# A change to a kernel

A Trainium2 kernel in Tile for eight cores. Each change is traced through the code before it is run; then its result is given, and at the end why.

## The reference

~~~python
import numpy as np
import jax
import jax.numpy as jnp
def _softmax(x, axis=-1):
    return jax.nn.softmax(x, axis=axis)
def _gelu(x):
    return jax.nn.gelu(x, approximate=True)
def _silu(x):
    return jax.nn.silu(x)
def _sigmoid(x):
    return jax.nn.sigmoid(x)
def _layernorm(x, axis=-1, eps=1e-05):
    m = jnp.mean(x, axis=axis, keepdims=True)
    v = jnp.var(x, axis=axis, keepdims=True)
    return (x - m) / jnp.sqrt(v + eps)
def _scatter_add(tgt, idx, src, axis=0):
    return tgt.at[idx].add(src)
def _segment_sum(src, seg, n):
    return jax.ops.segment_sum(src, seg, n)
kernel_name = 'mk_adaln_d1_jaxref_r4_58890e'
def setup_float32(seed: int=0):
    np.random.seed(seed)
    _w = jnp.asarray
    def _L0_attn_setup():
        import jax, jax.numpy as jnp
        import numpy as np
        B, T, EMB, HEADS = (4, 512, 256, 16)
        CHUNK = EMB // HEADS
        key = jax.random.key(0)
        kx, kq, kk, kv, ku = jax.random.split(key, 5)
        s = CHUNK ** (-0.5)
        return {'x': jax.random.normal(kx, (B, T, EMB), jnp.float32), 'Wq': jax.random.normal(kq, (CHUNK, CHUNK), jnp.float32) * s, 'Wk': jax.random.normal(kk, (CHUNK, CHUNK), jnp.float32) * s, 'Wv': jax.random.normal(kv, (CHUNK, CHUNK), jnp.float32) * s, 'Wu': jax.random.normal(ku, (EMB, EMB), jnp.float32) * EMB ** (-0.5), 'bu': jnp.zeros((EMB,), jnp.float32)}
    _L0_attn_in = _L0_attn_setup()
    def _L0_ffn_setup():
        import jax, jax.numpy as jnp
        import numpy as np
        E = 16
        K = 4
        NG = 4
        TG = 2
        SCALE = 2.5
        NORM_TOPK = True
        H = 256
        I = 128
        SH_I = I * 2
        B, S = (2, 512)
        key = jax.random.key(0)
        ks = jax.random.split(key, 9)
        def w(k, shape, fan_in):
            return jax.random.normal(k, shape, jnp.float32) * (1.0 / np.sqrt(fan_in))
        return {'hidden_states': jax.random.normal(ks[0], (B, S, H), jnp.float32), 'gate_w': w(ks[1], (E, H), H), 'gate_bias': jnp.zeros((E,), jnp.float32), 'Wg': w(ks[2], (E, I, H), H), 'Wu': w(ks[3], (E, I, H), H), 'Wd': w(ks[4], (E, H, I), I), 'Ws_g': w(ks[5], (SH_I, H), H), 'Ws_u': w(ks[6], (SH_I, H), H), 'Ws_d': w(ks[7], (H, SH_I), SH_I)}
    _L0_ffn_in = _L0_ffn_setup()
    _L0_c = _w((lambda *s: np.random.randn(*s).astype(np.float32) * 0.05)(1, 256))
    _L0_wmod = _w((lambda *s: np.random.randn(*s).astype(np.float32) * 0.05)(256, 6 * 256) * 256 ** (-0.5))
    _d = {'L0_attn_x': _L0_attn_in['x'], 'L0_attn_Wq': _L0_attn_in['Wq'], 'L0_attn_Wk': _L0_attn_in['Wk'], 'L0_attn_Wv': _L0_attn_in['Wv'], 'L0_attn_Wu': _L0_attn_in['Wu'], 'L0_attn_bu': _L0_attn_in['bu'], 'L0_ffn_gate_w': _L0_ffn_in['gate_w'], 'L0_ffn_gate_bias': _L0_ffn_in['gate_bias'], 'L0_ffn_Wg': _L0_ffn_in['Wg'], 'L0_ffn_Wu': _L0_ffn_in['Wu'], 'L0_ffn_Wd': _L0_ffn_in['Wd'], 'L0_ffn_Ws_g': _L0_ffn_in['Ws_g'], 'L0_ffn_Ws_u': _L0_ffn_in['Ws_u'], 'L0_ffn_Ws_d': _L0_ffn_in['Ws_d'], 'L0_c': _L0_c, 'L0_wmod': _L0_wmod}
    _x0 = _d['L0_attn_x']
    _d['L0_attn_x'] = jax.random.normal(jax.random.fold_in(jax.random.key(0), 1), (1, 4096, 256), dtype=_x0.dtype)
    del _x0
    return _d
def reference_float32(L0_attn_x, L0_attn_Wq, L0_attn_Wk, L0_attn_Wv, L0_attn_Wu, L0_attn_bu, L0_ffn_gate_w, L0_ffn_gate_bias, L0_ffn_Wg, L0_ffn_Wu, L0_ffn_Wd, L0_ffn_Ws_g, L0_ffn_Ws_u, L0_ffn_Ws_d, L0_c, L0_wmod):
    def _L0_attn_ref(x, Wq, Wk, Wv, Wu, bu):
        import jax, jax.numpy as jnp
        import numpy as np
        B, T, EMB, HEADS = (4, 512, 256, 16)
        CHUNK = EMB // HEADS
        b, t, d = x.shape
        h = HEADS
        c = d // h
        xh = x.reshape(b, t, h, c)
        scale = d ** (-0.25)
        q = jnp.einsum('bthc,oc->btho', xh, Wq) * scale
        k = jnp.einsum('bthc,oc->btho', xh, Wk) * scale
        v = jnp.einsum('bthc,oc->btho', xh, Wv)
        scores = jnp.einsum('bihc,bjhc->bhij', q, k)
        i = jnp.arange(t)[:, None]
        j = jnp.arange(t)[None, :]
        scores = jnp.where(j > i, -jnp.inf, scores)
        attn = jax.nn.softmax(scores, axis=-1)
        y = jnp.einsum('bhij,bjhc->bihc', attn, v).reshape(b, t, d)
        return y @ Wu.T + bu
    def _L0_ffn_ref(hidden_states, gate_w, gate_bias, Wg, Wu, Wd, Ws_g, Ws_u, Ws_d):
        import jax, jax.numpy as jnp
        import numpy as np
        E = 16
        K = 4
        NG = 4
        TG = 2
        SCALE = 2.5
        NORM_TOPK = True
        H = 256
        I = 128
        SH_I = I * 2
        B, S = (2, 512)
        x = hidden_states
        b, s, h = x.shape
        n = b * s
        xf = x.reshape(n, h)
        logits = xf @ gate_w.T
        scores = jax.nn.sigmoid(logits)
        sfc = scores + gate_bias
        epg = E // NG
        grp = sfc.reshape(n, NG, epg)
        g_scores = jax.lax.top_k(grp, 2)[0].sum(-1)
        _, gidx = jax.lax.top_k(g_scores, TG)
        gmask = jax.nn.one_hot(gidx, NG, dtype=sfc.dtype).sum(1)
        emask = jnp.repeat(gmask, epg, axis=1)
        masked = jnp.where(emask > 0, sfc, -jnp.inf)
        _, topk_idx = jax.lax.top_k(masked, K)
        topk_w = jnp.take_along_axis(scores, topk_idx, axis=1)
        if K > 1 and NORM_TOPK:
            topk_w = topk_w / (topk_w.sum(-1, keepdims=True) + 1e-20)
        topk_w = topk_w * SCALE
        cw = (jax.nn.one_hot(topk_idx, E, dtype=topk_w.dtype) * topk_w[..., None]).sum(1)
        hg = jnp.einsum('nh,eih->nei', xf, Wg)
        hu = jnp.einsum('nh,eih->nei', xf, Wu)
        act = jax.nn.silu(hg) * hu
        y = jnp.einsum('nei,ne,ehi->nh', act, cw, Wd)
        shared = jax.nn.silu(xf @ Ws_g.T) * (xf @ Ws_u.T) @ Ws_d.T
        y = y + shared
        return (x + y.reshape(b, s, h)).astype(hidden_states.dtype)
    x = L0_attn_x
    mod = (_silu(L0_c) @ L0_wmod).reshape(L0_c.shape[0], 6, 1, -1)
    sa, ca, ga, sb, cb, gb = (mod[:, 0], mod[:, 1], mod[:, 2], mod[:, 3], mod[:, 4], mod[:, 5])
    ga = (2 * (ga >= 0) - 1) * jnp.maximum(jnp.abs(ga), 0.25)
    gb = (2 * (gb >= 0) - 1) * jnp.maximum(jnp.abs(gb), 0.25)
    h = _layernorm(x, axis=-1) * (1 + ca) + sa
    x = x + ga * _L0_attn_ref(h, L0_attn_Wq, L0_attn_Wk, L0_attn_Wv, L0_attn_Wu, L0_attn_bu)
    h = _layernorm(x, axis=-1) * (1 + cb) + sb
    x = x + gb * _L0_ffn_ref(h, L0_ffn_gate_w, L0_ffn_gate_bias, L0_ffn_Wg, L0_ffn_Wu, L0_ffn_Wd, L0_ffn_Ws_g, L0_ffn_Ws_u, L0_ffn_Ws_d)
    return x
_drawn_inputs = setup_float32
def setup_float32(seed=0):
    import zlib
    import numpy as np
    out = dict(_drawn_inputs(seed))
    spreads = {'L0_attn_bu': (0.0, 0.1), 'L0_ffn_gate_bias': (0.0, 0.1)}
    factors = {}
    for name, (base, spread) in spreads.items():
        noise = np.random.default_rng([zlib.crc32(name.encode()), seed]).standard_normal(out[name].shape)
        drawn = base * np.exp(spread * noise) if base else spread * noise
        out[name] = jnp.asarray(drawn.astype(out[name].dtype))
    for name, factor in factors.items():
        out[name] = (out[name] * factor).astype(out[name].dtype)
    return out
def setup_inputs():
    return {k: jnp.asarray(v).astype(jnp.bfloat16) for k, v in setup_float32(0).items()}
def reference(**inputs):
    out = reference_float32(**{k: v.astype(jnp.float32) for k, v in inputs.items()})
    return jax.tree.map(lambda v: v.astype(jnp.bfloat16), out)
~~~

## The kernel

This version passes the check below. Parts that the changes do not touch are left out, as marked.

~~~python
from contextlib import ExitStack
import numpy as np
import ml_dtypes
from concourse import mybir, bass
from concourse.libnrt import (
    PhysicalAddress,
    get_dma_mask_from_physical,
    logical_to_physical_core_id,
)
ACT = mybir.ActivationFunctionType
ALU = mybir.AluOpType
AX = mybir.AxisListType
F32 = mybir.dt.float32
BF = mybir.dt.bfloat16
# ... lines 15 to 17 left out
T, D, H, C = 4096, 256, 16, 16
NB = 32
NQ = 512
# ... lines 21 to 26 stand in the diff
    ident = np.eye(128, dtype=np.float32)
    bm = np.zeros((128, 8, 32), np.float32)
    for p in range(128):
# ... lines 30 to 34 left out
    sel = np.zeros((128, 16, 128), np.float32)
    for e in range(16):
        sel[e, e, :] = 1.0
# ... lines 38 to 54 left out
def kernel(tc, ins, outs):
    nc = tc.nc
    V, S, G, P, SP = nc.vector, nc.scalar, nc.gpsimd, nc.tensor, nc.sync
# ... lines 58 to 62 left out
    def bc(ap, shape):
        return ap.to_broadcast(shape)
    with (
        tc.sbuf_pool(name="cst", bufs=1) as cst,
        tc.sbuf_pool(name="wk", bufs=2) as wk,
        tc.sbuf_pool(name="wst", bufs=24) as wst,
        tc.sbuf_pool(name="wks", bufs=3) as wks,
        tc.sbuf_pool(name="w1", bufs=1) as w1,
        tc.sbuf_pool(name="qpool", bufs=8) as qpool,
        tc.sbuf_pool(name="hpool", bufs=1) as hpool,
        tc.sbuf_pool(name="natp", bufs=1) as natp,
    ):
# ... lines 75 to 77 left out
        def tile_x():
            return psx.tile([128, 512], F32, name="side")
        def tile_v():
            return psv.tile([128, 512], F32, name="pv")
# ... lines 82 to 86 left out
        where = {}
# ... lines 88 to 91 left out
        region.enter_context(tc.manual_schedule(engines=ALL))
        if True:
# ... lines 94 to 108 left out
            xq = cst.tile([128, 4, D], BF, name="xq")
# ... lines 110 to 123 left out
            cw = cst.tile([128, 512 + 2048], BF, name="cw")
            S.dma_start(out=cw[:, 0:512], in_=cb_d[:, 0:512])
            ident = cw[:, 0:128]
            bm = cw[:, 128:384]
            rep = cw[:, 384:512]
            sel = cw[:, 512:2560].rearrange("p (e m) -> p e m", e=16)
# ... lines 130 to 166 left out
            def ln_chain(st, n, want_nb=False):
                def nt():
                    return wst.tile([128, 12], F32, name="ln")[:, 0:n]
                R = {}
                d, v, sm_, w, y, yk, t = (nt() for _ in range(7))
                R["mean"], R["r"] = nt(), nt()
                fs = [
                    lambda: V.tensor_tensor(out=d, in0=st[:, :, 1], in1=st[:, :, 4], op=ALU.subtract),
                    lambda: V.tensor_tensor(out=v, in0=st[:, :, 2], in1=st[:, :, 5], op=ALU.add),
                    lambda: V.scalar_tensor_tensor(out=d, in0=d, scalar=64.0, in1=d, op0=ALU.mult, op1=ALU.mult),
                    lambda: V.tensor_tensor(out=sm_, in0=st[:, :, 1], in1=st[:, :, 4], op=ALU.add),
                    lambda: V.scalar_tensor_tensor(out=w, in0=d, scalar=256 * 1e-5, in1=v, op0=ALU.add, op1=ALU.add),
                    lambda: V.tensor_scalar(out=R["mean"], in0=sm_, scalar1=0.5, scalar2=None, op0=ALU.mult),
                    lambda: V.tensor_scalar(
                        out=y.bitcast(I32), in0=w.bitcast(I32), scalar1=-0.5, scalar2=1597463007.0, op0=ALU.mult, op1=ALU.add),
                    lambda: V.tensor_tensor(out=t, in0=y, in1=y, op=ALU.mult),
                    lambda: V.tensor_scalar(out=yk, in0=y, scalar1=-5.0, scalar2=None, op0=ALU.mult),
                    lambda: V.tensor_tensor(out=w, in0=t, in1=w, op=ALU.mult),
                    lambda: V.scalar_tensor_tensor(out=t, in0=w, scalar=-4.2, in1=w, op0=ALU.add, op1=ALU.mult),
                    lambda: V.scalar_tensor_tensor(out=t, in0=t, scalar=7.0, in1=w, op0=ALU.add, op1=ALU.mult),
                    lambda: V.scalar_tensor_tensor(out=R["r"], in0=t, scalar=-7.0, in1=yk, op0=ALU.add, op1=ALU.mult),
                ]
                if want_nb:
                    R["nb"] = nt()
                    fs.append(lambda: V.scalar_tensor_tensor(
                        out=R["nb"], in0=sm_, scalar=-0.5, in1=R["r"], op0=ALU.mult, op1=ALU.mult))
                return fs, R
# ... lines 194 to 208 left out
            st = wk.tile([128, 12, 6], F32, name="st_k")
# ... lines 210 to 229 left out
            mcol = cst.tile([128, 8], F32, name="mcol")
# ... lines 231 to 248 left out
            zt = ztp[:].bitcast(BF)
            zqT = hpool.tile([128, 2, NQ], BF, name="hT")
# ... lines 251 to 259 left out
            for j in range(1, 3):
                S.activation(
                    out=VP[1][:, j, :, 0:16], in_=xp[1][j].rearrange("p (h c) -> p h c", h=16), func=ACT.Identity,
                    scale=rq[:, 5 + j : 6 + j], bias=R0["nb"][:, 5 + j : 6 + j])
# ... lines 264 to 276 left out
            Q = [qpool.tile([128, NQ], BF, name="Q") for _ in range(4)]
# ... lines 278 to 291 left out
            def prep_lists(bi):
                cols = [(pi, j) for pi in batches[bi] for j in range(len(pieces[pi]))]
                n = len(cols)
                stt = wk.tile([128, 12, 6], F32, name="st_k")
# ... lines 296 to 300 left out
                for c, (pi, j) in enumerate(cols):
                    def f(c=c, pi=pi, j=j):
                        last = j == len(pieces[pi]) - 1
                        v_write(pi, j, R["r"][:, c : c + 1], R["mean"][:, c : c + 1])
                        if last:
                            k_dma(pi)
                            ready.add(pi)
# ... lines 308 to 344 left out
            wdT = cst.tile([128, 18, D], BF, name="wdT")
            gwT = cst.tile([128, 2, 16], BF, name="gwT")
# ... lines 347 to 363 left out
            gbI = cst.tile([128, 2, D], BF, name="gbI")
            wuv = cst.tile([128, 4, D], BF, name="wuv")
# ... lines 366 to 380 left out
            def mm_rv():
# ... lines 382 to 384 left out
                for j in range(4):
                    for k in range(2):
                        c0 = 768 + 128 * j
# ... lines 388 to 416 left out
                pm = held["wuv"] = tile_x()
# ... lines 418 to 421 left out
                V.tensor_tensor(out=wuv[:, g, :], in0=held.pop("wuv")[:, 0:256], in1=gaB[:], op=ALU.mult)
# ... lines 423 to 432 left out
            tri = cst.tile([128, 2, 4, 4], F32, name="tri")
            gbh = cst.tile([128, 16], F32, name="gbh")
# ... lines 435 to 449 left out
            q1 = w1.tile([128, 1], F32, name="q1")
# ... lines 451 to 459 left out
            def ev_flag():
                V.tensor_scalar(out=flag[:], in0=held.pop("f")[0:1, 0:1], scalar1=0.5, scalar2=None, op0=ALU.is_gt)
            def guard_load():
                flags.append(nc.values_load(
                    flag[0:1, 0:1], min_val=0, max_val=1,
                    skip_runtime_bounds_check_because="a comparison wrote 0 or 1, and only a branch reads it"))
            def gb_diag():
                router_consts()
                V.memset(gbI[:], 0.0)
                for k in range(2):
                    V.tensor_tensor(out=gbI[:, k, k * 128 : (k + 1) * 128], in0=ident, in1=gbB[:, k * 128 : (k + 1) * 128], op=ALU.mult)
            def fold_wd(j):
# ... lines 472 to 511 stand in the diff
                    while us and us[0] == (off, j0 + n):
                        us.pop(0)
                        n += 1
                    ap = pt[:, j0 : j0 + n, off : off + 16]
                    mk = bc(mask[:].unsqueeze(1), [128, n, 16])
                    if shifted:
                        V.scalar_tensor_tensor(out=ap, in0=ap, scalar=3e38, in1=mk, op0=ALU.min, op1=ALU.mult)
                    else:
# ... lines 520 to 544 stand in the diff
                side.setdefault(ci, []).append(f)
            at(5, late_loads)
            def pair(ci, mm, ev, *a):
                at(ci, lambda: mm(*a))
                at(ci + 1, ev)
# ... lines 550 to 552 left out
            n1 = nch
            pair(n1 + 1, lambda: mm_mod("ga", 512, 256), lambda: clampg(gaB, held.pop("ga")[:, 0:256]))
            at(n1 + 3, lambda: zq_write(1))
# ... lines 556 to 563 left out
            at(n2 + 1, guard_cmp)
            pair(n2 + 3, mm_flag, ev_flag)
            at(n2 + 6, guard_load)
            at(n2 + 2, gb_diag)
            for j in range(9):
                at(n2 + 4 + j, lambda j=j: fold_wd(j))
            def alloc_recv():
                rv_ = cst.tile([128, 32, D], BF, name="XR")
                recv.extend(rv_[:, 8 * t : 8 * t + 8, :] for t in range(4))
            def clear_recv(t):
                V.memset(recv[t].rearrange("p r d -> p (r d)").bitcast(F32), 0.0)
            recv = []
# ... lines 576 to 591 stand in the diff
                    if next(prep, "end") == "end":
                        prepping = False
                        weight_transposes()
                for f in side.get(ci, []):
                    f()
# ... lines 597 to 781 stand in the diff
                tc.psum_pool(name="psb2", bufs=1) as psb,
                tc.sbuf_pool(name="ppt2", bufs=6) as ppt,
            ):
                nmask = natp.tile([128, 1024], F32, name="nmask")[:]
                nmb = cst.tile([128, 2, 1536], BF, name="wmod")[:, 0, 0:1024]
                SP.dma_start(out=nmb, in_=nm_d[bass.ds(pid, 1)].rearrange("o p m -> (o p) m"))
                V.tensor_scalar(out=nmask, in0=nmb, scalar1=-1.0, scalar2=1e30, op0=ALU.add, op1=ALU.mult)
                for g in range(4):
                    for t in range(4):
                        neg = natp.tile([128, 128], BF, name="neg")
                        V.memset(neg[:], 0.0)
                        for hh in range(4):
                            mx = natp.tile([128, 8], F32, name="mx")
                            for i in range(2 * t + 2):
                                sn = psv.tile([128, 512], F32, name="pv")
                                for c in range(4):
                                    pi, jj = where[4 * i + c]
                                    P.matmul(
                                        sn[:, 128 * c : 128 * c + 128],
                                        lhsT=Q[g][32 * hh : 32 * hh + 17, 128 * t : 128 * t + 128],
                                        rhs=KT[pi][32 * hh : 32 * hh + 17, jj, g, :],
                                        start=True, stop=True, tile_position=(32 * hh, 0), skip_group_check=True)
                                if i < 2 * t:
                                    V.tensor_reduce(out=mx[:, i : i + 1], in_=sn[:], axis=AX.X, op=ALU.max)
                                else:
                                    sm_ = wk.tile([128, 16, 32], F32, name="ot")[:].rearrange("p a b -> p (a b)")
                                    j = i - 2 * t
                                    V.tensor_tensor(out=sm_, in0=sn[:], in1=nmask[:, 512 * j : 512 * j + 512], op=ALU.add)
                                    V.tensor_reduce(out=mx[:, i : i + 1], in_=sm_, axis=AX.X, op=ALU.max)
                            m1 = natp.tile([128, 1], F32, name="m1")
                            V.tensor_reduce(out=m1[:], in_=mx[:, 0 : 2 * t + 2], axis=AX.X, op=ALU.max)
                            V.tensor_scalar(out=neg[:, 32 * hh + 16 : 32 * hh + 17], in0=m1[:], scalar1=-1.0, scalar2=None, op0=ALU.mult)
# ... lines 814 to 828 stand in the diff
                rank = arm.logical % 8
                base = arm.logical - rank
                dst = logical_to_physical_core_id(base, arm.node_id_4)
                if rank == 0:
# ... lines 833 to 837 left out
                    for t in range(4):
                        G.tensor_copy(out=recv[t][:, 0, :], in_=fin[t][:])
                        cc.wait_inc(cc.sems[t], total, acquire=[recv[t]])
                else:
                    pa_ = PhysicalAddress.from_phys(dst, node_id=arm.node_id_4)
                    for t in range(4):
                        cc.remote_dma(
                            recv[t][:, rank, :], fin[t][:], remote_sem=cc.sems[t], pid=pa_.pnc, routing_id=pa_.rid,
# ... lines 846 to 849 left out
~~~

## The check

Each version is built for the chip and then run in the instruction-level simulator with its race detector on. The run must end, and the outputs must be finite and agree with the reference within bounds. A version can fail by a data race, a semaphore race, a deadlock, NaN or inf, wrong values, a read of memory that it has not written, or a refusal by the build. The simulator fills memory that was never written with NaN and refuses most reads of bytes that still belong to an earlier tile. Tile gives a tile its slot at its first write; tiles of one tag take their slots in the order in which the code first writes them, while other ready work may be reordered; a deadlock over slots is found when the kernel is built.

## Change 1, to the kernel above

~~~diff
--- before.py
+++ after.py
@@ -21,6 +21,7 @@
 E = 16
 I = 128
 Q_SAFE = 1.05
+STEPS = 3
 def input_shard_spec():
     return {}
 def _consts():
@@ -472,40 +473,62 @@
                 V.tensor_tensor(
                     out=wdT[:, 2 * j : 2 * j + 2, :], in0=wdT[:, 2 * j : 2 * j + 2, :],
                     in1=bc(gbB[:].unsqueeze(1), [128, 2, D]), op=ALU.mult)
-            def width(bk):
-                return NQ - 16 * bk
-            slots = [[0]] + [[bk, 32 - bk] for bk in range(15, 0, -1)]
-            banks = [[(0, s[0], hh)] + [(width(s[0]), bk, hh) for bk in s[1:]] for s in slots for hh in range(4)]
-            halves = [[(0, 16, hh)] for hh in range(4)]
-            gch = [banks[0:3], banks[3:6], banks[6:8] + halves[0:1], halves[1:4]]
-            gch += [banks[i : i + 3] for i in range(8, 62, 3)] + [banks[62:64]]
-            chunks = [(g, ch) for g in range(4) for ch in gch]
-            nch = len(gch)
+            def bank_of(hh, bks, q0, q1):
+                us, off = [], 0
+                for bk in bks:
+                    c0 = max(16 * bk, q0)
+                    us.append((off, c0, q1 - c0, bk, hh))
+                    off += q1 - c0
+                return us
+            def size(bank):
+                return bank[-1][0] + bank[-1][2]
+            def banks_of(lists, q0, q1):
+                return [bank_of(hh, bks, q0, q1) for bks in lists for hh in range(4)]
+            full = banks_of([[0]] + [[bk, 32 - bk] for bk in range(15, 0, -1)], 0, NQ)
+            half = banks_of([[16]], 0, NQ)
+            whole = [full[0:3], full[3:6], full[6:8] + half[0:1], half[1:4]]
+            whole += [full[i : i + 3] for i in range(8, 62, 3)] + [full[62:64]]
+            lo = banks_of([[0, 1, 15], [2, 14, 3, 13], [4, 12, 5, 11], [6, 10, 7, 9]], 0, 256)
+            lo_s = banks_of([[8]], 0, 256)
+            lower = [lo[i : i + 3] for i in range(0, 12, 3)] + [lo[12:14] + lo_s[0:1], lo[14:16] + lo_s[1:2], lo_s[2:4]]
+            hi = banks_of(
+                [[bk, bk + 1] for bk in range(0, 16, 2)]
+                + [[16, 17, 31], [18, 30, 19, 29], [20, 28, 21, 27], [22, 26, 23, 25]], 256, NQ)
+            hi_s = banks_of([[24]], 256, NQ)
+            upper = [hi[i : i + 3] for i in range(0, 45, 3)]
+            upper += [hi[45:47] + hi_s[0:1], hi[47:48] + hi_s[1:2], hi_s[2:4]]
+            parts = [(g, 0, NQ, whole) for g in range(3)] + [(3, 0, 256, lower), (3, 256, NQ, upper)]
+            chunks, first = [], []
+            for pa_i, (g, _, _, chs) in enumerate(parts):
+                first.append(len(chunks))
+                chunks += [(g, ch, pa_i) for ch in chs]
+            first.append(len(chunks))
+            nch = len(whole)
             def units(ch):
-                return [(j, *bk[u]) for u in range(2) for j, bk in enumerate(ch) if u < len(bk)]
+                return [(j, *bk[u]) for u in range(4) for j, bk in enumerate(ch) if u < len(bk)]
             def emit_qk(ci):
-                g, ch = chunks[ci]
+                g, ch, _ = chunks[ci]
                 sc = tile_s(ci)
-                for j, off, bk, hh in units(ch):
+                for j, off, c0, w, bk, hh in units(ch):
                     pi, jj = where[bk]
                     P.matmul(
-                        sc[:, j, off : off + width(bk)],
+                        sc[:, j, off : off + w],
                         lhsT=KT[pi][32 * hh : 32 * hh + 17, jj, g, :],
-                        rhs=Q[g][32 * hh : 32 * hh + 17, 16 * bk : NQ],
+                        rhs=Q[g][32 * hh : 32 * hh + 17, c0 : c0 + w],
                         start=True, stop=True, tile_position=(32 * hh, 0), skip_group_check=True,
                     )
                 return sc
             def emit_exp(ci, sc, shifted=False):
-                g, ch = chunks[ci]
+                g, ch, _ = chunks[ci]
                 pt = ppt.tile([128, 3, 512], BF, name="pt")
-                ws = [bk[-1][0] + width(bk[-1][1]) for bk in ch]
+                ws = [size(bank) for bank in ch]
                 if len(set(ws)) == 1:
                     S.activation(out=pt[:, 0 : len(ch), 0 : ws[0]], in_=sc[:, 0 : len(ch), 0 : ws[0]], func=ACT.Exp)
                 else:
                     assert set(ws[:-1]) == {NQ}
                     a_, b_ = (v[:].rearrange("p a b -> p (a b)")[:, 0 : sum(ws)] for v in (pt, sc))
                     S.activation(out=a_, in_=b_, func=ACT.Exp)
-                us = [(off, j) for j, off, _, _ in units(ch)]
+                us = [(off, j) for j, off, c0, _, bk, _ in units(ch) if c0 == 16 * bk]
                 while us:
                     off, j0 = us.pop(0)
                     n = 1
@@ -520,25 +543,27 @@
                         G.tensor_tensor(out=ap, in0=ap, in1=mk, op=ALU.mult)
                 return pt
             def emit_pv(ci, pt, acc):
-                g, ch = chunks[ci]
-                last = ci % nch == nch - 1
-                for j, off, bk, hh in units(ch):
+                g, ch, part = chunks[ci]
+                last = ci == first[part + 1] - 1
+                for j, off, c0, w, bk, hh in units(ch):
                     pi, jj = where[bk]
                     P.matmul(
-                        acc[32 * hh : 32 * hh + 32, 16 * bk : NQ],
+                        acc[32 * hh : 32 * hh + 32, c0 : c0 + w],
                         lhsT=VP[pi][:, jj, 4 * g + hh, :],
-                        rhs=pt[:, j, off : off + width(bk)],
+                        rhs=pt[:, j, off : off + w],
                         start=(bk == 0), stop=last, tile_position=(0, 32 * hh), skip_group_check=True,
                     )
             On = [qpool.tile([128, NQ], BF, name="Q") for _ in range(4)]
-            def finish_group(acc, on):
-                ot = wk.tile([128, 16, 32], F32, name="ot")
-                V.transpose(ot[:].rearrange("p a b -> p (a b)"), acc[:])
-                rl = wk.tile([128, 16, 1], F32, name="rl")
-                V.reciprocal(out=rl[:], in_=ot[:, :, 16:17])
-                om = wk.tile([128, 16, 32], BF, name="om")
-                V.tensor_tensor(out=om[:], in0=ot[:], in1=bc(rl[:], [128, 16, 32]), op=ALU.mult)
-                V.transpose(on[:], om[:].rearrange("p a b -> p (a b)"))
+            def finish_part(acc, part):
+                g, q0, q1, _ = parts[part]
+                n = (q1 - q0) // 32
+                ot = wk.tile([128, 16, 32], F32, name="ot")[:, 0:n, :]
+                V.transpose(ot.rearrange("p a b -> p (a b)"), acc[:, q0:q1])
+                rl = wk.tile([128, 16, 1], F32, name="rl")[:, 0:n, :]
+                V.reciprocal(out=rl, in_=ot[:, :, 16:17])
+                om = wk.tile([128, 16, 32], BF, name="om")[:, 0:n, :]
+                V.tensor_tensor(out=om, in0=ot, in1=bc(rl, [128, n, 32]), op=ALU.mult)
+                V.transpose(On[g][:, q0:q1], om.rearrange("p a b -> p (a b)"))
             NCH = len(chunks)
             side = {}
             def at(ci, f):
@@ -576,16 +601,144 @@
             at(3 * nch, alloc_recv)
             for t in range(4):
                 at(3 * nch + 2 + 2 * t, lambda t=t: clear_recv(t))
+            x1 = cst.tile([128, 4, D], F32, name="x1")
+            hT = hpool.tile([128, 2, NQ], BF, name="hT")
+            cwT = w1.tile([16, NQ], BF, name="cwT")
+            def run(n, it):
+                for _ in range(n):
+                    if next(it, "end") == "end":
+                        return
+            def before_experts(h, bank):
+                q0 = 256 * h
+                ts = (2 * h, 2 * h + 1)
+                ap = bank()
+                for i, t in enumerate(ts):
+                    P.matmul(ap[:, 256 * i : 256 * i + 256], lhsT=ident, rhs=xq[:, t, :], start=True, stop=False, skip_group_check=True)
+                    for g in range(4):
+                        P.matmul(ap[:, 256 * i : 256 * i + 256], lhsT=On[g][:, t * 128 : (t + 1) * 128], rhs=wuv[:, g, :], start=False, stop=(g == 3), skip_group_check=True)
+                yield "pe"
+                st2 = wk.tile([128, 12, 6], F32, name="st_k")
+                for i in range(2):
+                    V.bn_stats(out=st2[:, i, :], in_=ap[:, 256 * i : 256 * i + 256])
+                yield
+                fs, R2 = ln_chain(st2[:, 0:2, :], 2)
+                for i, f in enumerate(fs):
+                    f()
+                    if i % 3 == 2:
+                        yield
+                z2 = []
+                for i in range(2):
+                    z = wk.tile([128, D], BF, name="z2")
+                    V.tensor_scalar(out=z[:], in0=ap[:, 256 * i : 256 * i + 256], scalar1=R2["mean"][:, i : i + 1], scalar2=R2["r"][:, i : i + 1], op0=ALU.subtract, op1=ALU.mult)
+                    z2.append(z)
+                    yield
+                for i, t in enumerate(ts):
+                    V.tensor_copy(out=x1[:, t, :], in_=ap[:, 256 * i : 256 * i + 256])
+                    yield
+                zt = bank()[:].bitcast(BF)
+                for k in range(2):
+                    for i in range(2):
+                        P.transpose(zt[:, 256 * k + 128 * i : 256 * k + 128 * i + 128], z2[i][:, k * 128 : (k + 1) * 128], ident)
+                yield "pe"
+                for k in range(2):
+                    V.tensor_scalar(out=hT[:, k, q0 : q0 + 256], in0=zt[:, 256 * k : 256 * k + 256], scalar1=mcol[:, 6 + k : 7 + k], scalar2=mcol[:, 4 + k : 5 + k], op0=ALU.mult, op1=ALU.add)
+                    yield
+                lg = bank()
+                for i, t in enumerate(ts):
+                    for k in range(2):
+                        P.matmul(lg[:, i * 16 : i * 16 + 16], lhsT=hT[:, k, t * 128 : (t + 1) * 128], rhs=gwT[:, k, :], start=(k == 0), stop=(k == 1), skip_group_check=True)
+                yield "pe"
+                th4 = wk.tile([128, 2, 16], F32, name="th4")
+                S.activation(out=th4[:], in_=lg[:, 0:32].rearrange("p (t e) -> p t e", t=2), func=ACT.Tanh, scale=0.5)
+                yield "act"
+                sf = wk.tile([128, 2, 16], F32, name="sf")
+                V.scalar_tensor_tensor(out=sf[:], in0=th4[:], scalar=0.5, in1=bc(gbh[:].unsqueeze(1), [128, 2, 16]), op0=ALU.mult, op1=ALU.add)
+                sg = wk.tile([128, 2, 16], F32, name="sg")
+                V.tensor_scalar(out=sg[:], in0=th4[:], scalar1=0.5, scalar2=0.5, op0=ALU.mult, op1=ALU.add)
+                yield
+                s4 = sf[:].rearrange("p t (g a b) -> p (t g) a b", g=4, a=2)
+                t1 = wk.tile([128, 8, 2], F32, name="t1")
+                t2 = wk.tile([128, 8, 2], F32, name="t2")
+                g1 = wk.tile([128, 8], F32, name="g1")
+                g2 = wk.tile([128, 8], F32, name="g2")
+                g3 = wk.tile([128, 8], F32, name="g3")
+                V.tensor_tensor(out=t1[:], in0=s4[:, :, :, 0], in1=s4[:, :, :, 1], op=ALU.max)
+                V.tensor_tensor(out=t2[:], in0=s4[:, :, :, 0], in1=s4[:, :, :, 1], op=ALU.min)
+                yield
+                V.tensor_tensor(out=g1[:], in0=t1[:, :, 0], in1=t1[:, :, 1], op=ALU.max)
+                V.tensor_tensor(out=g2[:], in0=t1[:, :, 0], in1=t1[:, :, 1], op=ALU.min)
+                V.tensor_tensor(out=g3[:], in0=t2[:, :, 0], in1=t2[:, :, 1], op=ALU.max)
+                yield
+                V.tensor_tensor(out=g2[:], in0=g2[:], in1=g3[:], op=ALU.max)
+                V.tensor_tensor(out=g1[:], in0=g1[:], in1=g2[:], op=ALU.add)
+                yield
+                ca_ = wk.tile([128, 8, 4], F32, name="ca_")
+                cb_ = wk.tile([128, 8, 4], F32, name="cb_")
+                gi = g1[:].rearrange("p (t g) -> p t g", t=2)
+                for t in range(2):
+                    a_i = bc(gi[:, t : t + 1, :], [128, 4, 4])
+                    a_j = bc(gi[:, t, :].unsqueeze(2), [128, 4, 4])
+                    V.tensor_tensor(out=ca_[:, 4 * t : 4 * t + 4, :], in0=a_i, in1=a_j, op=ALU.is_ge)
+                    V.tensor_tensor(out=cb_[:, 4 * t : 4 * t + 4, :], in0=a_i, in1=a_j, op=ALU.is_gt)
+                    yield
+                cm = wk.tile([128, 8, 8], F32, name="cm")
+                for j, c_ in enumerate((ca_, cb_)):
+                    V.tensor_tensor(out=cm[:, :, 4 * j : 4 * j + 4].rearrange("p (t j) i -> p t j i", t=2), in0=c_[:].rearrange("p (t j) i -> p t j i", t=2),
+                                    in1=bc(tri[:, j].unsqueeze(1), [128, 2, 4, 4]), op=ALU.mult)
+                yield
+                rk = wk.tile([128, 8, 1], F32, name="rk")
+                V.tensor_reduce(out=rk[:], in_=cm[:], axis=AX.X, op=ALU.add)
+                yield
+                pen = wk.tile([128, 8, 1], F32, name="pen")
+                V.tensor_scalar(out=pen[:], in0=rk[:], scalar1=1.5, scalar2=-1e30, op0=ALU.is_gt, op1=ALU.mult)
+                mf = wk.tile([128, 2, 16], F32, name="mf")
+                V.tensor_tensor(
+                    out=mf[:].rearrange("p t (g a) -> p (t g) a", g=4), in0=sf[:].rearrange("p t (g a) -> p (t g) a", g=4),
+                    in1=bc(pen[:], [128, 8, 4]), op=ALU.add)
+                yield
+                cwt = wk.tile([128, 2, 16], F32, name="cwt")
+                top = wk.tile([128, 2, 8], F32, name="top")
+                mr = wk.tile([128, 2, 16], F32, name="mr")
+                for t in range(2):
+                    V.max(out=top[:, t, :], in_=mf[:, t, :])
+                yield
+                V.memset(top[:, :, 4:8], 3e30)
+                yield
+                for t in range(2):
+                    V.match_replace(out=mr[:, t, :], in_to_replace=top[:, t, :], in_values=mf[:, t, :], imm_value=2e30)
+                yield
+                V.scalar_tensor_tensor(out=cwt[:], in0=mr[:], scalar=1e30, in1=sg[:], op0=ALU.is_gt, op1=ALU.mult)
+                sm = wk.tile([128, 2, 1], F32, name="sm")
+                yield
+                V.tensor_reduce(out=sm[:], in_=cwt[:], axis=AX.X, op=ALU.add)
+                yield
+                V.tensor_scalar(out=sm[:], in0=sm[:], scalar1=1e-20, scalar2=None, op0=ALU.add)
+                yield
+                V.reciprocal(out=sm[:], in_=sm[:])
+                yield
+                cwb = wk.tile([128, 2, 16], BF, name="cwb")
+                V.scalar_tensor_tensor(out=cwb[:], in0=cwt[:], scalar=2.5, in1=bc(sm[:], [128, 2, 16]), op0=ALU.mult, op1=ALU.mult)
+                yield "cw"
+                cp = bank()[:].bitcast(BF)
+                for i in range(2):
+                    P.transpose(cp[0:16, i * 128 : (i + 1) * 128], cwb[:, i, :], ident)
+                yield "pe"
+                V.tensor_copy(out=cwT[:, q0 : q0 + 256], in_=cp[0:16, 0:256])
+            early = before_experts(0, tile_x)
+            f4 = first[4]
+            plan = {2: 1, 3: 2, 4: 2, 5: 2, 6: 3, 8: 1, 9: 2, 10: 1, 11: 1, 12: 4, 13: 4, 14: 4, 15: 4, 16: 4}
+            for d, n in plan.items():
+                at(f4 + d, lambda n=n: run(n, early))
             scs = {0: emit_qk(0), 1: emit_qk(1)}
             acc = None
             prepping = True
             for ci in range(NCH):
-                if ci % nch == 0:
+                if ci in first:
                     acc = tile_v()
                 pt = emit_exp(ci, scs.pop(ci))
                 n_ = 0
                 while prepping:
-                    need = {where[u[2]][0] for c in chunks[ci : ci + 5] for u in units(c[1])}
+                    need = {where[u[4]][0] for c in chunks[ci : ci + 5] for u in units(c[1])}
                     if n_ >= 4 and need <= ready:
                         break
                     n_ += 1
@@ -597,185 +750,88 @@
                 if ci + 2 < NCH:
                     scs[ci + 2] = emit_qk(ci + 2)
                 emit_pv(ci, pt, acc)
-                if ci % nch == nch - 1:
-                    finish_group(acc, On[ci // nch])
+                if ci + 1 in first:
+                    finish_part(acc, chunks[ci][2])
+            run(99, early)
             psab_es.close()
             region.close()
         fin = [cst.tile([128, D], BF, name=f"fin{t}") for t in range(4)]
-        def tail():
+        def tail(rest_of_early):
+            es = ExitStack()
+            pyb = es.enter_context(tc.psum_pool(name="pyb", bufs=1))
+            pz = es.enter_context(tc.psum_pool(name="pz", bufs=2))
+            ph = es.enter_context(tc.psum_pool(name="ph", bufs=4))
+            ats = es.enter_context(tc.sbuf_pool(name="ats", bufs=1)).tile([128, 18, NQ], BF, name="ats")
+            def bank():
+                return pz.tile([128, 512], F32, name="zb")
             S.activation(out=warm[:], in_=warm[:], func=ACT.Silu)
-            ta_es = ExitStack()
-            pta = ta_es.enter_context(tc.psum_pool(name="pta", bufs=1))
-            x1 = cst.tile([128, 4, D], F32, name="x1")
-            st2 = wk.tile([128, 12, 6], F32, name="st_k")
-            ap_ = [pta.tile([128, 512], F32, name=f"ap{t}")[:, 0:256] for t in range(4)]
-            for t in range(4):
-                P.matmul(ap_[t], lhsT=ident, rhs=xq[:, t, :], start=True, stop=False)
-                for g in range(3):
-                    P.matmul(ap_[t], lhsT=On[g][:, t * 128 : (t + 1) * 128], rhs=wuv[:, g, :], start=False, stop=False)
-            for t in range(4):
-                P.matmul(ap_[t], lhsT=On[3][:, t * 128 : (t + 1) * 128], rhs=wuv[:, 3, :], start=False, stop=True)
-                V.bn_stats(out=st2[:, t, :], in_=ap_[t])
-            fs, R2 = ln_chain(st2[:, 0:4, :], 4, want_nb=True)
-            for f in fs:
-                f()
-            hT = hpool.tile([128, 2, NQ], BF, name="hT")
-            zt2 = [pta.tile([128, 1024], BF, name=f"zt{k}") for k in range(2)]
-            z2 = []
-            for t in range(4):
-                z = cst.tile([128, D], BF, name=f"z2{t}")
-                if t % 2 == 0:
-                    V.tensor_scalar(out=z[:], in0=ap_[t], scalar1=R2["mean"][:, t : t + 1], scalar2=R2["r"][:, t : t + 1], op0=ALU.subtract, op1=ALU.mult)
-                else:
-                    S.activation(out=z[:], in_=ap_[t], func=ACT.Identity, scale=R2["r"][:, t : t + 1], bias=R2["nb"][:, t : t + 1])
-                z2.append(z)
-            for k in range(2):
-                for t in (0, 2, 1, 3):
-                    P.transpose(zt2[k][:, t * 128 : (t + 1) * 128], z2[t][:, k * 128 : (k + 1) * 128], ident)
-            V.tensor_scalar(out=hT[:, 0, :], in0=zt2[0][:, 0:512], scalar1=mcol[:, 6:7], scalar2=mcol[:, 4:5], op0=ALU.mult, op1=ALU.add)
-            S.activation(out=hT[:, 1, :], in_=zt2[1][:, 0:512], func=ACT.Identity, scale=mcol[:, 7:8], bias=mcol[:, 5:6])
-            for t in range(4):
-                S.copy(out=x1[:, t, :], in_=ap_[t])
-            ta_es.close()
-            tb_es = ExitStack()
-            py = tb_es.enter_context(tc.psum_pool(name="py", bufs=1))
-            ph = tb_es.enter_context(tc.psum_pool(name="ph", bufs=3))
-            def hgu(e):
-                hp = ph.tile([128, 2, 512], F32, name="hp")
+            rest_of_early(bank)
+            ys = [tile_v(), pyb.tile([128, 512], F32, name="yb")]
+            order = [16, 17] + list(range(16))
+            cws, done = {}, {}
+            def hgu(h, e):
+                hp = ph.tile([128, 2, 256], F32, name="hp")
                 for j, w in enumerate((wgT, wuT)):
                     for k in range(2):
-                        P.matmul(hp[:, j, :], lhsT=w[:, k, e, :], rhs=hT[:, k, :], start=(k == 0), stop=(k == 1))
+                        P.matmul(hp[:, j, :], lhsT=w[:, k, e, :], rhs=hT[:, k, 256 * h : 256 * h + 256], start=(k == 0), stop=(k == 1), skip_group_check=True)
                 return hp
-            def silu(hp):
-                sl = wks.tile([128, NQ], BF, name="sl")
+            def cw_pair(h, e):
+                hp = ph.tile([128, 2, 256], F32, name="hp")
+                for j in range(2):
+                    P.matmul(hp[:, j, :], lhsT=sel[0:16, e + j, :], rhs=cwT[:, 256 * h : 256 * h + 256], start=True, stop=True, skip_group_check=True)
+                cf = wk.tile([128, 2, 256], BF, name="cwf")
+                S.copy(out=cf[:], in_=hp[:])
+                for j in range(2):
+                    cws[h, e + j] = cf[:, j, :]
+            def act_of(h, e, hp):
+                i = order.index(e)
+                a = ats[:, i, 256 * h : 256 * h + 256]
+                sl = wks.tile([128, 256], BF, name="sl")
                 S.activation(out=sl[:], in_=hp[:, 0, :], func=ACT.Silu)
-                return sl
-            lg = tile_v()
-            for t in range(4):
-                for k in range(2):
-                    P.matmul(lg[:, t * 16 : t * 16 + 16], lhsT=hT[:, k, t * 128 : (t + 1) * 128], rhs=gwT[:, k, :], start=(k == 0), stop=(k == 1), skip_group_check=True)
-            th4 = wk.tile([128, 4, 16], F32, name="th4")
-            S.activation(out=th4[:], in_=lg[:, 0:64].rearrange("p (t e) -> p t e", t=4), func=ACT.Tanh, scale=0.5)
-            early = [16, 17, 0]
-            hps = {e: hgu(e) for e in early}
-            sls = {e: silu(hps[e]) for e in early}
-            sf = wk.tile([128, 4, 16], F32, name="sf")
-            V.scalar_tensor_tensor(out=sf[:], in0=th4[:], scalar=0.5, in1=bc(gbh[:].unsqueeze(1), [128, 4, 16]), op0=ALU.mult, op1=ALU.add)
-            sg = wk.tile([128, 4, 16], F32, name="sg")
-            V.tensor_scalar(out=sg[:], in0=th4[:], scalar1=0.5, scalar2=0.5, op0=ALU.mult, op1=ALU.add)
-            s4 = sf[:].rearrange("p t (g a b) -> p (t g) a b", g=4, a=2)
-            t1 = wk.tile([128, 16, 2], F32, name="t1")
-            t2 = wk.tile([128, 16, 2], F32, name="t2")
-            g1 = wk.tile([128, 16], F32, name="g1")
-            g2 = wk.tile([128, 16], F32, name="g2")
-            g3 = wk.tile([128, 16], F32, name="g3")
-            V.tensor_tensor(out=t1[:], in0=s4[:, :, :, 0], in1=s4[:, :, :, 1], op=ALU.max)
-            V.tensor_tensor(out=t2[:], in0=s4[:, :, :, 0], in1=s4[:, :, :, 1], op=ALU.min)
-            V.tensor_tensor(out=g1[:], in0=t1[:, :, 0], in1=t1[:, :, 1], op=ALU.max)
-            V.tensor_tensor(out=g2[:], in0=t1[:, :, 0], in1=t1[:, :, 1], op=ALU.min)
-            V.tensor_tensor(out=g3[:], in0=t2[:, :, 0], in1=t2[:, :, 1], op=ALU.max)
-            V.tensor_tensor(out=g2[:], in0=g2[:], in1=g3[:], op=ALU.max)
-            V.tensor_tensor(out=g1[:], in0=g1[:], in1=g2[:], op=ALU.add)
-            ca_ = wk.tile([128, 16, 4], F32, name="ca_")
-            cb_ = wk.tile([128, 16, 4], F32, name="cb_")
-            gi = g1[:].rearrange("p (t g) -> p t g", t=4)
-            for t in range(4):
-                a_i = bc(gi[:, t : t + 1, :], [128, 4, 4])
-                a_j = bc(gi[:, t, :].unsqueeze(2), [128, 4, 4])
-                V.tensor_tensor(out=ca_[:, 4 * t : 4 * t + 4, :], in0=a_i, in1=a_j, op=ALU.is_ge)
-                V.tensor_tensor(out=cb_[:, 4 * t : 4 * t + 4, :], in0=a_i, in1=a_j, op=ALU.is_gt)
-            cm = wk.tile([128, 16, 8], F32, name="cm")
-            V.tensor_tensor(out=cm[:, :, 0:4].rearrange("p (t j) i -> p t j i", t=4), in0=ca_[:].rearrange("p (t j) i -> p t j i", t=4),
-                            in1=bc(tri[:, 0].unsqueeze(1), [128, 4, 4, 4]), op=ALU.mult)
-            V.tensor_tensor(out=cm[:, :, 4:8].rearrange("p (t j) i -> p t j i", t=4), in0=cb_[:].rearrange("p (t j) i -> p t j i", t=4),
-                            in1=bc(tri[:, 1].unsqueeze(1), [128, 4, 4, 4]), op=ALU.mult)
-            rk = wk.tile([128, 16, 1], F32, name="rk")
-            V.tensor_reduce(out=rk[:], in_=cm[:], axis=AX.X, op=ALU.add)
-            pen = wk.tile([128, 16, 1], F32, name="pen")
-            V.tensor_scalar(out=pen[:], in0=rk[:], scalar1=1.5, scalar2=-1e30, op0=ALU.is_gt, op1=ALU.mult)
-            mf = wk.tile([128, 4, 16], F32, name="mf")
-            V.tensor_tensor(
-                out=mf[:].rearrange("p t (g a) -> p (t g) a", g=4), in0=sf[:].rearrange("p t (g a) -> p (t g) a", g=4),
-                in1=bc(pen[:], [128, 16, 4]), op=ALU.add)
-            cwt = wk.tile([128, 4, 16], F32, name="cwt")
-            top = wk.tile([128, 4, 8], F32, name="top")
-            mr = wk.tile([128, 4, 16], F32, name="mr")
-            for t in range(4):
-                V.max(out=top[:, t, :], in_=mf[:, t, :])
-            V.memset(top[:, :, 4:8], 3e30)
-            for t in range(4):
-                V.match_replace(out=mr[:, t, :], in_to_replace=top[:, t, :], in_values=mf[:, t, :], imm_value=2e30)
-            V.scalar_tensor_tensor(out=cwt[:], in0=mr[:], scalar=1e30, in1=sg[:], op0=ALU.is_gt, op1=ALU.mult)
-            sm = wk.tile([128, 4, 1], F32, name="sm")
-            V.tensor_reduce(out=sm[:], in_=cwt[:], axis=AX.X, op=ALU.add)
-            V.tensor_scalar(out=sm[:], in0=sm[:], scalar1=1e-20, scalar2=None, op0=ALU.add)
-            V.reciprocal(out=sm[:], in_=sm[:])
-            cwb = wk.tile([128, 4, 16], BF, name="cwb")
-            V.scalar_tensor_tensor(out=cwb[:], in0=cwt[:], scalar=2.5, in1=bc(sm[:], [128, 4, 16]), op0=ALU.mult, op1=ALU.mult)
-            cwT_ps = py.tile([128, 512], F32, name="yp")[:].bitcast(BF)
-            for t in range(4):
-                P.transpose(cwT_ps[0:16, t * 128 : (t + 1) * 128], cwb[:, t, :], ident)
-            cwT = w1.tile([16, NQ], BF, name="cwT")
-            V.tensor_copy(out=cwT[:], in_=cwT_ps[0:16, 0:512])
-            def down_h(yp, t, first):
-                for k in range(2):
-                    P.matmul(yp, lhsT=hT[:, k, t * 128 : (t + 1) * 128], rhs=gbI[:, k, :], start=(first and k == 0), stop=False, skip_group_check=True)
-            def down(yp, t, e, a, last):
-                P.matmul(yp, lhsT=a[:, t * 128 : (t + 1) * 128], rhs=wdT[:, e, :], start=False, stop=last, skip_group_check=True)
-            def final(yp, t):
-                V.tensor_tensor(out=fin[t][:], in0=yp, in1=x1[:, t, :], op=ALU.add)
-            ats = tb_es.enter_context(tc.sbuf_pool(name="ats", bufs=1)).tile([128, 18, NQ], BF, name="ats")
-            acts, cwf = [], {}
-            pend = []
-            def cw_pair(e):
-                hp = ph.tile([128, 2, 512], F32, name="hp")
-                for j in range(2):
-                    P.matmul(hp[:, j, :], lhsT=sel[0:16, e + j, :], rhs=cwT[:], start=True, stop=True)
-                cf = wk.tile([128, 2, NQ], BF, name="cwf")
-                S.copy(out=cf[:], in_=hp[:])
-                cwf[e], cwf[e + 1] = cf[:, 0, :], cf[:, 1, :]
-            def act_of(e, hp, sl):
-                i = len(acts)
-                a = ats[:, i, :]
                 if e < 16:
-                    tt = wk.tile([128, NQ], BF, name="tt")
+                    tt = wks.tile([128, 256], BF, name="tt")
                     V.tensor_tensor(out=tt[:], in0=hp[:, 1, :], in1=sl[:], op=ALU.mult)
-                    V.tensor_tensor(out=a, in0=tt[:], in1=cwf[e], op=ALU.mult)
+                    (G if h == 0 else V).tensor_tensor(out=a, in0=tt[:], in1=cws[h, e], op=ALU.mult)
                 else:
                     V.tensor_tensor(out=a, in0=hp[:, 1, :], in1=sl[:], op=ALU.mult)
-                acts.append((e, a))
-                pend.append((e, a))
-            def down_step():
-                for t in range(2):
-                    down(yp01[t], t, *pend[0], False)
-                pend.pop(0)
-            act_of(16, hps[16], sls[16])
-            act_of(17, hps[17], sls[17])
-            cw_pair(0)
-            act_of(0, hps[0], sls[0])
-            yp01 = [tile_v()[:, 0:256], py.tile([128, 512], F32, name="yp")[:, 0:256]]
-            for e in range(1, 16):
-                hp = hgu(e)
-                sl = silu(hp)
-                if e == 1:
+                done[h, e] = a
+            def down_h(h):
+                for i in range(2):
+                    for k in range(2):
+                        t = 2 * h + i
+                        P.matmul(ys[h][:, 256 * i : 256 * i + 256], lhsT=hT[:, k, t * 128 : (t + 1) * 128], rhs=gbI[:, k, :], start=(k == 0), stop=False, skip_group_check=True)
+            def down(h, e, ii=(0, 1)):
+                for i in ii:
+                    P.matmul(ys[h][:, 256 * i : 256 * i + 256], lhsT=done[h, e][:, 128 * i : 128 * i + 128], rhs=wdT[:, e, :], start=False, stop=(e == 15), skip_group_check=True)
+            def final(t):
+                V.tensor_tensor(out=fin[t][:], in0=ys[t // 2][:, 256 * (t % 2) : 256 * (t % 2) + 256], in1=x1[:, t, :], op=ALU.add)
+            late = before_experts(1, bank)
+            LAG = 3
+            work = [(h, e) for h in range(2) for e in order]
+            for i, (h, e) in enumerate(work):
+                if i == 2:
+                    run(1, late)
+                if h == 0 and e < 16 and e % 2 == 0 or h == 1 and e < 16 and e % 2 == 0:
+                    if h == 1 and e == 0:
+                        run(99, late)
+                    cw_pair(h, e)
+                hp = hgu(h, e)
+                if e == 17:
+                    down_h(h)
+                if i >= LAG:
+                    down(*work[i - LAG])
+                act_of(h, e, hp)
+                if h == 0 and i >= 2:
+                    run(STEPS, late)
+                if i == 18 + LAG - 1:
                     for t in range(2):
-                        down_h(yp01[t], t, True)
-                if e % 2 == 1 and e < 15:
-                    cw_pair(e + 1)
-                down_step()
-                act_of(e, hp, sl)
-            for i, (e, a) in enumerate(pend):
-                for t in range(2):
-                    down(yp01[t], t, e, a, i == len(pend) - 1)
-            for t in range(2):
-                final(yp01[t], t)
-            for t in range(2, 4):
-                yp = ph.tile([128, 2, 512], F32, name="hp")[:, 0, 0:256]
-                down_h(yp, t, True)
-                for i, (e, a) in enumerate(acts):
-                    down(yp, t, e, a, i == 17)
-                final(yp, t)
-            tb_es.close()
+                        final(t)
+            for w in work[-LAG:-1]:
+                down(*w)
+            for i in range(2):
+                down(1, 15, (i,))
+                final(2 + i)
+            es.close()
         with tc.If(flags[0] > 0, preferred_fallthrough_block=False) as cmp:
             with (
                 tc.psum_pool(name="psa2", bufs=1) as psa,
@@ -814,15 +870,17 @@
                         tp = psv.tile([128, 512], F32, name="pv")[:].bitcast(BF)
                         P.transpose(tp[:, 0:128], neg[:], ident)
                         V.tensor_tensor(out=Q[g][:, 128 * t : 128 * t + 128], in0=tp[:, 0:128], in1=Q[g][:, 128 * t : 128 * t + 128], op=ALU.add)
-                    acc_ = tile_v()
-                    for ci in range(g * nch, (g + 1) * nch):
-                        emit_pv(ci, emit_exp(ci, emit_qk(ci), True), acc_)
-                    finish_group(acc_, On[g])
+                    for part, pr in enumerate(parts):
+                        if pr[0] == g:
+                            acc_ = tile_v()
+                            for ci in range(first[part], first[part + 1]):
+                                emit_pv(ci, emit_exp(ci, emit_qk(ci), True), acc_)
+                            finish_part(acc_, part)
             with tc.manual_schedule(engines=ALL):
-                tail()
+                tail(lambda bank: run(99, before_experts(0, bank)))
         with cmp.Else():
             with tc.manual_schedule(engines=ALL):
-                tail()
+                tail(lambda bank: None)
         att_es.close()
         with tc.collective(replica_groups=[list(range(8))], shared_outs=recv, sems=4) as cc:
             for arm in tc.SwitchCoreId([POOL]):
~~~

### Trace

1. Hunks in order.
 - `STEPS = 3`: a constant for pacing.
 - Chunk builder: `bank_of`, `banks_of`, `parts`, `first`; units become `(j, off, c0, w, bk, hh)`; group 3 is split into query columns 0:256 and 256:512. Touches `sc`, `pt`, `acc`.
 - `finish_part` replaces `finish_group` and works on a column range of `acc` and `On[g]`.
 - `x1`, `hT`, `cwT` are created before the loop. `before_experts(h, bank)` is a generator, run for h=0 as side work with `tile_x`.
 - `tail(rest_of_early)`: pools `pyb`, `pz`, `ph`; `hp` becomes [128, 2, 256]; `ys` holds two token tiles per PSUM bank; loop over 36 (h, e) items with `LAG = 3`.
 - The fallback arm loops over parts and calls `tail` with a rerun of the first half.

2. Do the new chunks cover the right columns?
 - Lower lists, q 0:256: `[0, 1, 15]` has widths 256+240+16 = 512; `[2, 14, 3, 13]` has 224+32+208+48 = 512; block 8 has 128. Blocks 0 to 15 each appear once.
 - Upper: `[0, 1]` is 256+256; `[16, 17, 31]` is 256+240+16; `[22, 26, 23, 25]` is 160+96+144+112 = 512; block 24 has 128. All 32 blocks appear.
 - Chunk counts: `whole` is 4+18+1 = 23, `lower` 7, `upper` 18. So `first = [0, 23, 46, 69, 76, 94]`.
 - Mixed chunks have sizes such as 512, 512, 128 or 512, 128, so `assert set(ws[:-1]) == {NQ}` holds. `lo_s[2:4]` and `hi_s[2:4]` have equal sizes.
 Coverage is complete.

3. Is the causal mask still applied on the right units? `if c0 == 16 * bk` keeps diagonal units. In the upper part bk=3 has c0 = 256 against 48, so it is unmasked, and every query there lies after that block. bk=16 has 256 == 256 and is masked. `need` reads `u[4]`, which is bk in the new tuple. Correct.

4. Do the PV flags still accumulate? `start=(bk == 0)`. Lower chunk 0 starts hh 0 to 2 and chunk 1 starts hh 3; each writes only its own 32 partitions. The Trainium skill's PSUM page makes the clear per bank and 32-partition quadrant, so hh 3's start leaves the others alone. In the upper part bk=0 covers 256:512 before any other block of that hh. In QK each bank of a chunk has one hh, hence one row tile, so within a chunk no two row tiles write one bank. `last = ci == first[part + 1] - 1` hits 75 and 93. Sound.

5. Is `finish_part` legal? n is 8 or 16; `acc[:, q0:q1]` starts at a multiple of 32 columns, so 32×32 blocks map as before, and `On[g][:, q0:q1]` receives them. The next part's `acc = tile_v()` is written only after the transpose reads the old one. No cycle appears.

6. Is the early half fed before it reads? It begins at chunk 76+2. It reads `On[3][:, 0:256]`, written by `finish_part` at chunk 75; `xq` is loaded ahead of the chunk loop, and `wuv` and `mcol` come from earlier side work as far as printed. The last plan step is chunk 92, below 94, and `run(99, early)` drains the rest before `psab_es.close()`. With a single `side` slot, `ap` is last read by the `x1` copies, before `zt` is first written; `lg` and `cp` follow the same order. Lines that size `psx` are left out, but even one slot works.

7. Are the `ap` and `lg` accumulations safe with two tiles per bank? For `ap`, i=0 runs identity (start) and four g matmuls to the end; only then does i=1 start. The second start clears bits of finished columns, and no later matmul adds to them. `lg` likewise finishes k=0, 1 for i=0 before i=1. `hgu` finishes each j before the next. Data is untouched by a clear, so these close.

8. PSUM space in the tail: `pyb` 1 bank, `pz` 2, `ph` 4 × (2·256·4 = 2048 bytes) = 4, plus the `pv` slot: 8. The old tail used 1 + 6 + 1 = 8, so it fits. In SBUF, `sl`, `tt` and `cwf` shrink and the four `z2` tiles in `cst` leave.

9. Do the GpSimd multiplies touch PSUM? `(G if h == 0 else V).tensor_tensor(out=a, in0=tt[:], in1=cws[h, e], ...)`: `ats`, `tt` and `cwf` are all SBUF. Legal.

10. Does the late half arrive in time? At i=2 one step runs, then three steps at each i from 2 to 17: 49 in all, more than the generator's roughly 40 yields. `hT[:, :, 256:512]` is written after about 13 steps, near i=6; `hgu(1, 16)` comes at i=18. `run(99, late)` precedes `cw_pair(1, 0)`. The two `pz` slots and the two `z2` slots are recycled in program order. No wait cycle is seen.

11. Do the output groups in `ys[h]` accumulate? `down_h(h)` runs at e=17 (i=1 for h=0), before the first `down` at i=3:
 `for i in range(2): for k in range(2): ... ys[h][:, 256 * i : 256 * i + 256] ... start=(k == 0), stop=False`.
 By hand for h=0:
 - i=0, k=0: start, clears the bank's bits, writes columns 0:256, sets their bits.
 - i=0, k=1: adds into 0:256. Columns 0:256 now hold hT·gbI for tile 0.
 - i=1, k=0: start=True on columns 256:512. Those bytes are 1024:2048 of the same 2 KiB bank, on the same 128 partitions.
 The PSUM page says a start clears the written-bits of the whole bank over the quadrants written, not only of the addressed columns, and that a second open group's start makes the first group's next matmul overwrite. Bits of 0:256 are now clear, though the data remains.
 - i=1, k=1: adds into 256:512.
 - At i=3, `down(0, 16)` on columns 0:256 has start=False: bits clear, so it overwrites. The hT·gbI sum for tile 0 is gone.
 - Later `down` calls add normally, through e=15.

12. Does anything restore the term? `final(0)` adds only `x1[:, 0, :]`. `gbI` is ident times `gbB`, so the lost term is gb·h, the inner residual of `x + y.reshape(...)`. The old tail gave every `yp` its own bank with one group, so it had no second start. `skip_group_check=True` removes a check here, and the skill says such a clear raises no error.

13. Size: |gb| ≥ 0.25 by the reference clamp and h is a layer-normalised value of order one, so the error is about 0.25 per element or more. h=1 repeats it in `pyb` for tile 2. Half of the tokens are affected, in both arms of the If. The values stay finite and every byte read has been written.

14. Weighing: chunks, masks, slots, banks and orders close on the printed lines. The fault in step 11 follows on every schedule, since matmuls issue in program order on one engine. No earlier refusal or race was found. The forecast is finite outputs with token tiles 0 and 2 lacking gb·h, hence wrong values.

Verdict before the run: it gives wrong values (chance of passing: 9 in 100).

### Result

The version gave wrong values.

~~~text
AssertionError: relative error 1.655961e-01 > 2e-2
assert 0.1655960777518137 < 0.02
~~~

## Trying a fix

Step 11 names the fault. The relative error 0.1656 against 0.02 fits token tiles 0 and 2 losing their `gbI` term. Each `ys[h]` bank needs one start, on its first matmul; columns 256:512 then find clear bits and overwrite.

~~~diff
--- before.py
+++ after.py
@@ -800,5 +800,5 @@
                     for k in range(2):
                         t = 2 * h + i
-                        P.matmul(ys[h][:, 256 * i : 256 * i + 256], lhsT=hT[:, k, t * 128 : (t + 1) * 128], rhs=gbI[:, k, :], start=(k == 0), stop=False, skip_group_check=True)
+                        P.matmul(ys[h][:, 256 * i : 256 * i + 256], lhsT=hT[:, k, t * 128 : (t + 1) * 128], rhs=gbI[:, k, :], start=(i == 0 and k == 0), stop=False, skip_group_check=True)
             def down(h, e, ii=(0, 1)):
                 for i in ii:
~~~

The single start clears all four quadrants of the bank. Each column half is then overwritten once and accumulates through expert 15. Losing about 0.25 per element on half of the tokens gives an error near 0.17, so little room is left for a second fault. `ap`, `lg` and `hp` finish each group before the next start. No tile, slot or order changes. A small error hidden beneath the large one remains the risk. Chance of passing: 93 in 100.

The patched version passed the check.

The pass confirms that one start per `ys[h]` bank is enough and that no second fault showed within the check's bounds; the patched version was not run on a chip. The patch cures the fault, adds no order and gives up nothing of the change. No other printed place needs it. The forecast's "about 0.25 per element" and "near 0.17" are estimates: the failing run printed only a relative error.

## Why change 1 failed

The deciding rule is on the Trainium skill's PSUM page: a start clears the written-bits of the whole 2 KiB bank over the quadrants written and leaves the data. Before the change, each `yp` was a PSUM tile of its own holding one group, so no second start could fall inside an open group. A chip would be harmed as well: the page reports the same clearing on trn2, with wrong numbers and no error.

The trace in hindsight. The forecast before the first run was right. Step 11 decided it, by walking the four `down_h` matmuls and the first `down` against the bank-wide clear; step 12 confirmed that nothing restores the term. Step 10 has a wrong number: "roughly 40 yields". Counted from the code, the generator has 33, the `ln_chain` loop giving 4 and the `ca_` loop 2; the 49 steps still exhaust it. The estimate in step 13 was not measured element by element. The patched version, differing from the failing one in one line, settles the open doubts on mask, chunk cover, PSUM space, slot order and the GpSimd operands as far as the check (build and simulator) goes. Step 6 rested partly on left-out lines for `psx` and the side work.

To carry over. When a change packs two accumulation groups into one PSUM bank on the same quadrants, list the matmuls in issue order and check that no start falls between another group's first and last matmul.
